# A change to a kernel

A Trainium2 kernel in raw Bass. Each change is traced through the code before it is run; then its result is given, and at the end why.

## The inputs

From the reference program:

~~~python
kernel_name = 'mk_decoder_preln_d1_seqx_r8_6795c0'
~~~

The reference program's inputs, by name, type and shape:

~~~text
x: float32 [128, 64, 128]
ctx_1024: float32 [128, 64, 128]
mask_BxS2_if1: int32 [128, 64]
L0_attn_Wq: float32 [128, 128]
L0_attn_Wk: float32 [128, 128]
L0_attn_Wv: float32 [128, 128]
L0_attn_Wo: float32 [128, 128]
L0_ffn_ln_scale: float32 [128]
L0_ffn_ln_bias: float32 [128]
L0_ffn_gate_w: float32 [8, 128]
L0_ffn_Wg: float32 [8, 128, 256]
L0_ffn_Wu: float32 [8, 128, 256]
L0_ffn_Wd: float32 [8, 256, 128]
L0_ffn_sWg: float32 [128, 256]
L0_ffn_sWu: float32 [128, 256]
L0_ffn_sWd: float32 [256, 128]
~~~

## The kernel

This version passes the check below. Parts that the changes do not touch are left out, as marked.

~~~python
import numpy as np
import concourse.bass as bass
from concourse import mybir
from contextlib import ExitStack
F32 = mybir.dt.float32
BF16 = mybir.dt.bfloat16
F32R = mybir.dt.float32r
I32 = mybir.dt.int32
ALU = mybir.AluOpType
ACT = mybir.ActivationFunctionType
AX = mybir.AxisListType.X
P = 128
SEQS, T, D = 128, 64, 128
TOKENS = SEQS * T
H, DH = 16, 8
HALF = DH // 2
# ... lines 17 to 19 left out
GS = GT * P // T
GN = GT * P
R, C = 8, 2
NP = GS // 2
RH = R // 2
PN = 2 * R * T
TQ = T // 2
QUARTERS = [(s, q) for s in range(2) for q in (0, TQ)]
E9 = DH + 1
SHARED_FROM = GROUPS + 2
BEHIND = 4
RING = 4
E, INTER, TOP = 8, 256, 2
CH = INTER // P
LN_EPS, DEN_EPS, TOP_EPS = 1e-5, 1e-6, 1e-5
SCALE = DH ** -0.5
# ... lines 36 to 40 left out
ROW = D + 2
# ... lines 42 to 46 left out
TILE_BITS = 7
C_STEPS = 21
X_FIRST = 4 * GT
B_LOADS = 4
# ... lines 51 to 57 stand in the diff
def shape_constants():
    c = np.zeros((P, CONST_N), np.float32)
    def part(name):
        return c[:, CONST_AT[name]:CONST_AT[name] + CONST[name]]
    p = np.arange(P)
    part("ident")[:] = np.eye(P)
    part("late")[:] = np.where((p % T)[:, None] < np.arange(T)[None, :], NEVER, 0.0)
    inv = np.float32(10000.0) ** (-np.arange(HALF, dtype=np.float32) / np.float32(HALF))
    ang = (p % T).astype(np.float32)[:, None] * inv[None, :].astype(np.float32)
# ... lines 67 to 73 stand in the diff
    part("region")[:] = np.arange(E)[None, :] * REGION
    n = np.arange(GT * TOP)
    part("place")[:] = p[:, None] + (n // TOP * P + n % TOP * TOKENS)[None, :]
    part("upto")[:] = np.tril(np.ones((E, E))).reshape(1, -1)
    part("tile")[:] = np.arange(TILE_MAX)[None, :]
    return c
def on(g):
    return not isinstance(g, int) or 0 <= g < GROUPS
def since(g, first):
    return not isinstance(g, int) or g >= first
def decoder_block(nc, x, ctx, mask, wq, wk, wv, wo, ln_scale, ln_bias, gate_w, wg, wu, wd, swg, swu, swd,
                  consts, out):
    routed = nc.dram_tensor("routed", [E * REGION + SPARE * P, ROW], F32, kind="Internal").ap()
    mixed = nc.dram_tensor("mixed", [TOP * TOKENS, D], F32, kind="Internal").ap()
    with ExitStack() as stack:
        def sb(name, shape, dt=F32):
            room_of[name] = -(-nc.sbuf_base // SB_ALIGN) * SB_ALIGN
            return stack.enter_context(nc.sbuf_tensor(name, shape, dt))
# ... lines 92 to 94 left out
        pair_x = stack.enter_context(nc.psum_tensor("pair_x", [P, PN], F32))
        pair_y = stack.enter_context(nc.psum_tensor("pair_y", [P, PN], F32))
        banks = [pair[:, n * 512:(n + 1) * 512] for pair in (pair_x, pair_y) for n in range(2)]\
            + [stack.enter_context(nc.psum_tensor(f"bank{n}", [P, 512], F32)) for n in range(4, 8)]
        A_O, B_O, FRONT0, FRONT1 = 4, 5, 6, 7
        S_UP, S_O = ((0, 1), (2, 3)), (4, 5)
        F_UP, F_HT, F_X, F_O = (0, 1, 2), (3, 4), 6, (5, 7)
        X = sb("X", [P, TILES, D])
        xfT = sb("xfT", [P, TOKENS])
        con = sb("con", [P, CONST_N])
        wqkvT = sb("wqkvT", [P, 3 * D])
        woT = sb("woT", [P, D])
# ... lines 107 to 109 left out
        shared_up_w = sb("shared_up_w", [P, 2, INTER])
        shared_down_w = sb("shared_down_w", [P, CH, D])
        shares = sb("shares", [P, P], BF16)
        before = sb("before", [P, P], BF16)
        ones = sb("ones", [P, P], BF16)
        never = sb("never", [P, C, T], BF16)
        query = sb("query", [P, T], BF16)
        minus_half = sb("minus_half", [P, GT])
# ... lines 118 to 125 stand in the diff
        a_nm = sb("a_nm", [P, GT])
        a_xn = sb("a_xn", [P, GT, D])
        a_xnT = sb("a_xnT", [P, GN])
        qk = sb("qk", [P, GT * 2 * D])
# ... lines 130 to 137 stand in the diff
        a_den = sb("a_den", [P, 2, R * C])
        a_rec = sb("a_rec", [P, 2, R * C])
        a_y = sb("a_y", [P, GT, D])
        a_yT = sb("a_yT", [P, GN])
        b_stat = sb("b_stat", [P, GT, 6])
# ... lines 143 to 145 left out
        b_xn = sb("b_xn", [P, GT, D])
        ctxP = sb("ctxP", [P, GT, D])
        ctxD = sb("ctxD", [P, GS, D])
        maskB = sb("maskB", [P, GN], I32)
        ctxT = sb("ctxT", [P, 2, GN])
        bias = sb("bias", [P, 2, GN], BF16)
        Kblk = sb("Kblk", [P, RING, 2, RH, T])
        Cblk = sb("Cblk", [P, 2, GS, 2, C, RH // 2, 2, E9])
        mx = sb("mx", [P, 2, 2 * R])
        Ex = sb("Ex", [P, 2, 2, 2, RH, T])
        ExT = sb("ExT", [P, 2, 2, R // 2, C, T])
        b_rec = sb("b_rec", [P, 2, R * C])
# ... lines 158 to 182 left out
        t_end = sb("t_end", [1, E])
        t_ge = Kblk[0:1].rearrange("p m s r n -> p (m s r n)")[:, 0:TILE_MAX * E].rearrange("p (n e) -> p n e", e=E)
        t_e = sb("t_e", [1, TILE_MAX])
        t_st = sb("t_st", [1, TILE_MAX])
# ... lines 187 to 193 stand in the diff
            .rearrange("p (m c n) -> p m c n", m=2, c=CH)
        WUP_N = E * 2 * INTER
        wup_hi = in_room_of("xfT", "wup_hi", [P, E, 2, INTER], F32R)
        wup_lo = in_room_of("KQ", "wup_lo", [P, E, 2, INTER], F32R)
        f_x = in_room_of("ExT", "f_x", [P, UNROLL, ROW], F32)
        f_xT_hi = in_room_of("phi", "f_xT_hi", [P, 3, P], F32R)
        f_xT_lo = in_room_of("qT", "f_xT_lo", [P, 3, P], F32R)
        s_x_hi = in_room_of("qk", "s_x_hi", [P, 2, GN], F32R)
        s_x_lo = in_room_of("rot", "s_x_lo", [P, 2, GN], F32R)
        shared_up_hi = in_room_of("a_xn", "shared_up_hi", [P, 2, INTER], F32R)
        shared_up_lo = in_room_of("a_xnT", "shared_up_lo", [P, 2, INTER], F32R)
        f_sg, f_h, f_hT = (room[:, n * 3 * INTER:(n + 1) * 3 * INTER].rearrange("p (m i) -> p m i", i=INTER)
                           for room, n in ((qk[:, :], 0), (rot[:, :], 0), (Am[:].rearrange("p m i s r n -> p (m i s r n)"), 0)))
        f_y = in_room_of("Ex", "f_y", [P, UNROLL, D], F32)
        y_in = Cblk[:].rearrange("p m b i c r q e -> p (m b i c r q e)")
# ... lines 209 to 215 stand in the diff
            c_ps c_posd c_hitd c_atd c_read c_idxd c_tick c_sc0 c_sc1
            t_ch t_done t_spare t_padded
            s_xh s_xl s_up s_si s_hd s_dn s_ac
            f_xT_ps f_xTd f_xTl w_hi w_lo f_up f_si f_hd f_hT_ps f_hTd f_dn f_yd
            y_ad y_sum y_st""".split()
        S = {n: stack.enter_context(nc.semaphore(n)) for n in names}
# ... lines 222 to 256 left out
        def _(sp):
# ... lines 258 to 265 left out
            def load_ctx(j):
                sp.dma_start(ctxP[:, :, :], ctx_p[:, group(j), :]).then_inc(S["b_in"], 16)
                for half in range(2):
                    sp.dma_start(ctxD[half * T:(half + 1) * T, :, :],
                                 ctx_v[:, bass.ds(j * GS, GS), :]).then_inc(S["b_in"], 16)
                sp.dma_start(maskB[:, :], mask[bass.ds(j * GS, GS), :].rearrange("b k -> (b k)")
                             .rearrange("(o n) -> o n", o=1).to_broadcast([P, GN])).then_inc(S["b_in"], 16)
# ... lines 273 to 276 left out
            sp.dma_start(shared_down_w[:, :, :], swd.rearrange("(c i) d -> i c d", c=CH)).then_inc(S["s_in"], 16)
# ... lines 278 to 282 left out
            with sp.Fori(1, GROUPS) as j:
# ... lines 284 to 286 left out
                sp.wait_ge(S["b_bi"], j)
                sp.wait_ge(S["b_cTd"], j)
                load_ctx(j)
            sp.wait_ge(S["a_s"], NP * GROUPS)
            sp.wait_ge(S["b_s"], NP * GROUPS)
            for n, w in enumerate((wg, wu)):
                sp.dma_start(wup[:, :, n, :], w.rearrange("e d i -> d e i")).then_inc(S["ffw_in"], 16)
# ... lines 294 to 328 left out
        def _(pe):
# ... lines 330 to 333 left out
            pe.transpose(banks[1][:, 0:E], b_xn[0:E, 0, :], ident[0:E, 0:E]).then_inc(S["set_ps"], 1)
            pe.wait_ge(S["set_z"], 1)
            pe.wait_ge(S["set_d"], SET_DVE)
            pe.matmul(banks[1][:, E:2 * E], rot[:, 0:P], rot[:, P:P + E], start=True, stop=True).then_inc(S["set_ps2"], 1)
            pe.wait_ge(S["set_cp"], 2)
            def a_norm_T(f, d):
# ... lines 340 to 342 left out
                elif since(f, 1):
                    pe.wait_ge(S["a_ph"], 2 * f)
                for t in range(GT):
                    ins = pe.transpose(banks[FRONT0][:, t * P:(t + 1) * P], a_xn[:, t, :], ident)
                ins.then_inc(S["a_xnT_ps"], 1)
            def a_project(f, h):
                if on(h):
                    pe.wait_ge(S["b_cTd"], h + 1)
                elif f >= 1:
                    pe.wait_ge(S["a_ph"], 2 * f)
                pe.wait_ge(S["a_xnTd"], f + 1)
                for m, bank in enumerate((FRONT1, FRONT0)):
                    for t in range(2):
                        n = 2 * m + t
                        ins = pe.matmul(banks[bank][:, t * 2 * D:(t + 1) * 2 * D], a_xnT[:, n * P:(n + 1) * P],
                                        wqkvT[:, 0:2 * D], start=True, stop=True)
                    ins.then_inc(S["a_qk_ps"], 1)
            def a_project_v(f):
                pe.wait_ge(S["a_qkd"], 2 * f + 1)
                for b in range(GS):
                    for c in range(C):
                        ins = pe.matmul(banks[FRONT1][c * T:(c + 1) * T, b * T:(b + 1) * T],
                                        a_xnT[:, b * T:(b + 1) * T],
                                        wqkvT[:, 2 * D:3 * D].rearrange("p (i c x) -> p c i x", i=2, c=C)[:, c],
                                        start=True, stop=True)
                ins.then_inc(S["a_v_ps"], 1)
            def turned_T(bank, a):
                v = rot[:, :].rearrange("p (t a d) -> p t a d", t=GT, a=2)
                w = phi[:, :].rearrange("p (t a d) -> p t a d", t=GT, a=2)
                for t in range(GT):
                    out_t = banks[bank][:, t * P:(t + 1) * P]
                    pe.matmul(out_t, v[:, t, a, :], ident, start=True, stop=False, is_transpose=True)
                    ins = pe.matmul(out_t, w[:, t, a, :], ident, start=False, stop=True, is_transpose=True)
                return ins
            def a_q_T(f, h, c):
# ... lines 378 to 381 left out
                elif on(h):
                    pe.wait_ge(S["a_x1"], h + 1)
                else:
                    pe.wait_ge(S["a_vd"], C * f + C)
                turned_T(FRONT1, 0).then_inc(S["a_qT_ps"], 1)
            def a_k_T(f, h, d):
                if on(d):
                    pe.wait_ge(S["c_read"], d + 1)
# ... lines 390 to 399 stand in the diff
                    pe.wait_ge(S["a_am"], NP * a + j)
                for i in range(2):
                    half = slice(i * T, (i + 1) * T)
# ... lines 403 to 415 stand in the diff
                    pe.wait_ge(S["a_yd"], 2 * a + 1)
                elif j == 0:
                    if not since(a, 1):
                        pe.wait_ge(S["set_cp"], 3)
                    pe.wait_ge(S["a_vd"], C * a + C)
                    if since(a, 1):
                        pe.wait_ge(S["a_yd"], 2 * a)
                num = banks[A_O][:, j % 2 * H * E9:(j % 2 + 1) * H * E9]\
                    .rearrange("p (i c r e) -> p i c r e", i=2, c=C, e=E9)
                for r in range(R):
                    for s, q in QUARTERS:
                        ins = pe.matmul(num[s * T + q:s * T + q + TQ, r // RH, :, r % RH, :],
                                        Am[:, j % 2, r // RH, s, r % RH, q:q + TQ],
                                        Vblk[:, par, 2 * j + s, r, :, :], start=True, stop=True)
                ins.then_inc(S["a_av"], 1)
            def a_out_T(h, f, d):
                pe.wait_ge(S["a_yd"], 2 * h + 2)
                if on(f):
                    pe.wait_ge(S["a_qkd"], 2 * f + 2)
                elif on(d):
                    pe.wait_ge(S["c_ch"], C_STEPS * d + 1)
                for t in range(GT):
                    ins = pe.transpose(banks[FRONT0][:, t * P:(t + 1) * P], a_y[:, t, :], ident)
                ins.then_inc(S["a_yT_ps"], 1)
            def a_out(h, f):
                if on(f):
                    pe.wait_ge(S["a_vd"], C * f + C)
                else:
                    pe.wait_ge(S["b_cTd"], h + 1)
                pe.wait_ge(S["a_yTd"], h + 1)
                for t in range(GT):
                    ins = pe.matmul(banks[FRONT1][:, t * D:(t + 1) * D], a_yT[:, t * P:(t + 1) * P], woT[:, :],
                                    start=True, stop=True)
                ins.then_inc(S["a_o"], 1)
# ... lines 450 to 456 stand in the diff
                    ins = pe.transpose(banks[FRONT1][:, b * P:(b + 1) * P], ctxP[:, b, :], ident)
                ins.then_inc(S["b_cT_ps"], 1)
            def b_norm_T(h, f):
                pe.wait_ge(S["b_xnd"], GT * h + GT)
                if on(f):
                    pe.wait_ge(S["a_ph"], 2 * f + 1)
# ... lines 463 to 489 stand in the diff
                    pe.wait_ge(S["a_am"], NP * a + a_j + 1)
                else:
                    pe.wait_ge(S["b_eTd"], NP * b + j)
                for s in range(2):
                    for rp in range(R // 2):
                        ins = pe.transpose(banks[s][:, rp * P:(rp + 1) * P],
                                           Ex[:, j % 2, rp // 2, s, rp % 2 * 2:rp % 2 * 2 + 2, :]
                                           .rearrange("p r n -> p (r n)"), ident)
                ins.then_inc(S["b_eT_ps"], 1)
            def b_values(b, j, par):
                pe.wait_ge(S["b_eTd"], NP * b + j + 1)
                if j == NP // 2:
                    pe.wait_ge(S["b_yd"], 2 * b + 1)
                elif j == 0:
                    pe.wait_ge(S["b_cb"], 4 * b + 4)
                    if since(b, 1):
                        pe.wait_ge(S["b_yd"], 2 * b)
                for n in range(R):
                    i, c, r = n // RH, n // 2 % C, n % 2
# ... lines 509 to 515 stand in the diff
            def c_norm_T(c, h, par):
                pe.wait_ge(S["c_xf"], GT * c + GT)
                if on(h):
                    pe.wait_ge(S["a_x1"], h + 1)
                for t in range(GT):
                    ins = pe.transpose(banks[FRONT1][:, t * P:(t + 1) * P], c_row[:, par, t, 0, 0:D], ident)
                ins.then_inc(S["c_xfT_ps"], 1)
            def c_logits(c, f, d):
                if on(f):
                    pe.wait_ge(S["a_ph"], 2 * f + 2)
# ... lines 526 to 528 left out
                for t in range(GT):
                    ins = pe.matmul(banks[FRONT0][:, t * E:(t + 1) * E], c_xfT[:, t * P:(t + 1) * P], gateT[:, :],
                                    start=True, stop=True)
                ins.then_inc(S["c_lg_ps"], 1)
            def c_positions(d, h):
                pe.wait_ge(S["c_seld"], d + 1)
                if on(h):
                    pe.wait_ge(S["a_yTd"], h + 1)
                bank = banks[FRONT0]
                pe.matmul(bank[:, 0:GT * E], before[:, :], c_sel[:, :, :].rearrange("p t e -> p (t e)"),
                          start=True, stop=False, skip_group_check=True)
                for t in range(GT - 1):
                    later = GT - 1 - t
                    pe.matmul(bank[:, (t + 1) * E:GT * E], ones[:, :],
                              c_sel[:, t:t + 1, :].to_broadcast([P, later, E]), start=False, stop=False,
                              skip_group_check=True)
# ... lines 545 to 548 left out
            def s_up(i):
                if i == 0:
                    pe.wait_ge(S["s_in"], 3 * 16)
                    pe.wait_ge(S["w_lo"], 1)
                    pe.wait_ge(S["a_yd"], 2 * GROUPS)
                    pe.wait_ge(S["b_eTd"], NP * GROUPS)
                pe.wait_ge(S["s_xl"], i + 1)
                for c in range(CH):
                    if i:
                        pe.wait_ge(S["s_hd"], CH * i + c - 1)
                    for m in range(2):
                        for n, (w_part, x_part) in enumerate(((shared_up_hi, s_x_hi), (shared_up_hi, s_x_lo),
# ... lines 561 to 564 left out
            def s_down(i):
                pe.wait_ge(S["s_hd"], CH * i + CH)
# ... lines 567 to 570 left out
                for t in range(GT):
                    for c in range(CH):
                        ins = pe.matmul(banks[S_O[i % 2]][:, t * D:(t + 1) * D], s_h[:, i % 2, c, t * P:(t + 1) * P],
                                        shared_down_w[:, c, :], start=(c == 0), stop=(c == CH - 1))
                ins.then_inc(S["s_dn"], 1)
            def step(s, par):
                f, a, h, b, c, d = s + 1, s, s - 1, s - 2, s - 3, s - BEHIND
                odd = 1 - par
# ... lines 579 to 586 stand in the diff
                        b_ctx_T(h, a)
                    if j == 0 and on(f):
                        a_norm_T(f, d)
                    if j == 1 and on(h):
# ... lines 591 to 598 stand in the diff
                        b_probs_T(last_b, last_j, a, j)
                    if j == (0 if s_is_last(s) else 2) and on(d):
                        c_positions(d, h)
                    shared(s, 2 * j)
# ... lines 603 to 625 left out
            pe.wait_ge(S["ffw_in"], (2 + CH) * 16)
            pe.wait_ge(S["w_lo"], 1 + E)
            pe.wait_ge(S["t_done"], 1)
            def tile_T(t, u):
# ... lines 630 to 633 left out
                pe.transpose(banks[F_X][:, 0:P], f_x[:, u, 0:D], ident).then_inc(S["f_xT_ps"], 1)
# ... lines 635 to 652 left out
            def tile_down(t, u, e):
# ... lines 654 to 657 left out
                for c in range(CH):
                    ins = pe.matmul(banks[F_O[n % 2]][:, 0:D], f_hT[:, u % 3, c * P:(c + 1) * P],
                                    wdn[:, bass.ds(e, 1), c, :].rearrange("p o d -> p (o d)"),
                                    start=(c == 0), stop=(c == CH - 1))
# ... lines 662 to 676 left out
        @block.scalar
        def _(act):
            act.wait_ge(S["set_ps"], 1)
            act.copy(wqkvT[:, :], banks[0][:, 0:3 * D]).then_inc(S["set_cp"], 1)
# ... lines 681 to 688 stand in the diff
                    act.activation(dst(t), src(t), ACT.Identity, bias=nm[:, t:t + 1], scale=rs[:, t:t + 1]).then_inc(s_xn, 1)
            def x_tile(i):
                return lambda t: X[:, bass.ds(i * GT + t, 1), :].rearrange("p o d -> p (o d)")
            def a_norm(f):
                if since(f, 1):
                    act.wait_ge(S["a_xnT_ps"], f)
                normalise(f, x_tile(f), a_rs, a_nm, lambda t: a_xn[:, t, :], S["a_rsd"], S["a_xnd"])
            def a_norm_evac(f):
                act.wait_ge(S["a_xnT_ps"], f + 1)
                act.copy(a_xnT[:, :], banks[FRONT0][:, :]).then_inc(S["a_xnTd"], 1)
            def a_qk_evac(f):
                if since(f, 1):
                    act.wait_ge(S["a_ph"], 2 * f)
                for m, bank in enumerate((FRONT1, FRONT0)):
                    act.wait_ge(S["a_qk_ps"], 2 * f + m + 1)
                    act.copy(qk[:, m * GN:(m + 1) * GN], banks[bank][:, :]).then_inc(S["a_qkd"], 1)
            def a_v_evac(f, par):
                if since(f, 2):
                    act.wait_ge(S["a_av"], NP * (f - 1))
                else:
                    act.wait_ge(S["set_z"], SET_ZERO)
                act.wait_ge(S["a_v_ps"], f + 1)
                for c in range(C):
                    rows = slice(c * T, (c + 1) * T)
                    act.copy(Vblk[rows, par, :, :, c, 0:DH],
                             banks[FRONT1][rows, :].rearrange("p (b r e) -> p b r e", r=R, e=DH))\
                        .then_inc(S["a_vd"], 1)
            def a_exp(f):
                for m, (bank, s_T) in enumerate(((FRONT1, S["a_qT_ps"]), (FRONT0, S["a_kT_ps"]))):
                    act.wait_ge(s_T, f + 1)
                    act.activation(qk[:, m * GN:(m + 1) * GN], banks[bank][:, :], ACT.Relu, scale=-1.0)\
# ... lines 720 to 732 stand in the diff
            def a_mask(a, j):
                act.wait_ge(S["a_s"], NP * a + j + 1)
                if since(a, 1) or j >= 2:
                    act.wait_ge(S["a_av"], NP * a + j - 1)
                act.activation(Am[:, j % 2].rearrange("p i s r n -> p (i s r n)"), pair_x[:, :], ACT.Relu)\
                    .then_inc(S["a_am"], 1)
            def b_context(h, par, i):
                act.wait_ge(S["b_in"], B_LOADS * 16 * (h + 1))
                if since(h, 2):
                    act.wait_ge(S["b_av"], NP * (h - 1))
                src = ctxD[:, :, :].rearrange("p b (i r q e) -> p i q b r e", i=2, q=2, e=DH)
                for q in range(2):
                    act.activation(Cblk[:, par, :, i, :, :, q, 0:DH].rearrange("p b c r e -> p b (c r) e"), src[:, i, q],
                                   ACT.Copy, scale=halves[:, q:q + 1])\
                        .then_inc(S["b_cb"], 1)
            def b_norm(h):
                if since(h, 1):
                    act.wait_ge(S["b_qT_ps"], h)
                normalise(h, x_tile(h), b_rs, b_nm, lambda t: b_xn[:, t, :], S["b_rsd"], S["b_xnd"])
            def b_norm_evac(h, par):
# ... lines 753 to 761 stand in the diff
                act.activation(probs, probs, ACT.Exp, scale=SCALE).then_inc(S["b_e"], 1)
            def b_probs_evac(b, j):
                act.wait_ge(S["b_eT_ps"], NP * b + j + 1)
                if since(b, 1) or j >= 2:
                    act.wait_ge(S["b_av"], NP * b + j - 1)
                act.copy(ExT[:, j % 2].rearrange("p s r c q -> p (s r c q)"), pair_x[:, :]).then_inc(S["b_eTd"], 1)
            def c_norm(c, par):
                if since(c, 2):
                    act.wait_ge(c_sc[par], 16 * TOP * GT // 2 * (c - par))
                normalise(c, x_tile(c), c_rs, c_nm, lambda t: c_row[:, par, t, 0, 0:D], S["c_rsd"], S["c_xf"])
            def c_norm_evac(c, par):
                act.wait_ge(S["c_xfT_ps"], c + 1)
                if since(c, 1):
                    act.wait_ge(S["c_lg_ps"], c)
                act.copy(c_xfT[:, :], banks[FRONT1][:, :]).then_inc(S["c_xfTd"], 1)
            def c_keep(c):
                act.wait_ge(S["c_xfTd"], c + 1)
                act.copy(xfT[:, bass.ds(c * GN, GN)], c_xfT[:, :]).then_inc(S["c_keep"], 1)
            def c_second_row(c, par):
                act.wait_ge(S["c_xf"], GT * c + GT)
                act.copy(c_row[:, par, :, 1, 0:D], c_row[:, par, :, 0, 0:D]).then_inc(S["c_cp"], 1)
            def c_exp(c):
                act.wait_ge(S["c_ch"], C_STEPS * c + 3)
                for t in range(GT):
                    act.activation(c_p[:, t, :], c_p[:, t, :], ACT.Exp, scale=-1.0, bias=c_m[:, t:t + 1]).then_inc(S["c_ex"], 1)
            def s_high(i):
                if i >= 2:
                    act.wait_ge(S["s_up"], CH * (i - 1))
                else:
                    act.wait_ge(S["a_ph"], 2 * GROUPS)
                act.wait_ge(S["c_keep"], i + 1)
                act.copy(s_x_hi[:, i % 2, :], xfT[:, i * GN:(i + 1) * GN]).then_inc(S["s_xh"], 1)
            def s_silu(i):
                for c in range(CH):
                    act.wait_ge(S["s_up"], i * CH + c + 1)
                    if i:
                        act.wait_ge(S["s_hd"], (i - 1) * CH + c + 1)
                    act.activation(s_sg[:, c, :], banks[S_UP[c][0]][:, :], ACT.Silu).then_inc(S["s_si"], 1)
            def step(s, par):
                e, f, a, h, b, c, d = s + 2, s + 1, s, s - 1, s - 2, s - 3, s - BEHIND
                odd = 1 - par
                for k in range(GS):
# ... lines 804 to 808 left out
                    if k == 5 and on(c):
                        c_norm_evac(c, odd)
# ... lines 811 to 815 left out
                        a_qk_evac(f)
                    if k == 2 and on(h):
                        a_out_evac(h)
                    if k == 3 and on(c):
# ... lines 820 to 827 stand in the diff
                        b_exp(b, j)
                    if k == 7 and on(c):
                        c_keep(c)
                        c_second_row(c, odd)
# ... lines 832 to 835 left out
                    if k in (2, 4) and on(h):
                        b_context(h, odd, k // 2 - 1)
                    if k == 2 and on(f):
                        a_v_evac(f, odd)
# ... lines 840 to 845 left out
            def tile_T_evac(t, u):
# ... lines 847 to 850 left out
                act.copy(f_xT_hi[:, u % 3, :], banks[F_X][:, 0:P]).then_inc(S["f_xTd"], 1)
            def tile_silu(t, u):
                act.wait_ge(S["f_up"], t * UNROLL + u + 1)
                act.activation(f_sg[:, u % 3, :], banks[F_UP[u % 3]][:, 0:INTER], ACT.Silu).then_inc(S["f_si"], 1)
            def tile_end(t, u):
                act.wait_ge(S["f_dn"], t * UNROLL + u + 1)
                act.activation(f_y[:, u, :], banks[F_O[(t * UNROLL + u) % 2]][:, 0:D], ACT.Copy, scale=f_x[:, u, D:D + 1]).then_inc(S["f_yd"], 1)
# ... lines 858 to 867 left out
        def _(pool):
            pool.memset(rot[:, 0:P], 1.0).then_inc(S["set_z"], 1)
            pool.memset(pad[:, :], 0.0).then_inc(S["set_z"], 1)
            pool.memset(shares[:, :], 1.0 / T).then_inc(S["set_z"], 1)
# ... lines 872 to 874 left out
            pool.memset(Vblk[:, :, :, :, :, :], 0.0).then_inc(S["set_z"], 1)
# ... lines 876 to 878 left out
            rows = row.rearrange("p (s r o) -> p s r o", s=1, o=1).to_broadcast([P, 2, RH, T])
# ... lines 880 to 896 left out
            def a_block(g, j, par):
                if j == 0:
                    pool.wait_ge(S["a_ph"], 2 * g + 1)
                if since(g, 1):
                    pool.wait_ge(S["a_s"], NP * (g - 1) + j + 1)
                build(Qblk, qT[:, par, :], j).then_inc(S["a_qb"], 1)
            def b_block(g, j, par):
                if j == 0:
                    pool.wait_ge(S["b_cTd"], g + 1)
                if since(g, 1):
                    pool.wait_ge(S["b_s"], NP * (g - 1) + j + 1)
                build(Kblk, ctxT[:, par, :], j).then_inc(S["b_kb"], 1)
            def b_bias(h, par):
                pool.tensor_scalar(bias[:, par, :], maskB[:, :], 0.0, MASKED, ALU.is_equal, ALU.mult)\
                    .then_inc(S["b_bi"], 1)
            def a_rope(f):
                pool.wait_ge(S["a_qkd"], 2 * f + 2)
                if since(f, 1):
                    pool.wait_ge(S["a_kT_ps"], f)
                src = qk[:, :].rearrange("p (n s f) -> p n s f", s=2, f=HALF)
                dst = phi[:, :].rearrange("p (n s f) -> p n s f", s=2, f=HALF)
# ... lines 918 to 934 left out
            def split_shared_weights():
                pool.wait_ge(S["s_in"], 3 * 16)
                pool.wait_ge(S["a_xnT_ps"], GROUPS)
                pool.wait_ge(S["a_vd"], C * GROUPS)
# ... lines 939 to 942 left out
            def split_weights(e):
                pool.wait_ge(S["ffw_in"], (2 + CH) * 16)
                pool.wait_ge(S["s_up"], CH * (WUP_N // GN))
                pool.tensor_copy(wup_hi[:, e, :, :], wup[:, e]).then_inc(S["w_hi"], 1)
                pool.wait_ge(S["w_hi"], e + 2)
                pool.tensor_tensor(wup_lo[:, e, :, :], wup[:, e], wup_hi[:, e, :, :], ALU.subtract).then_inc(S["w_lo"], 1)
            def step(s, par):
                e, f, a, h, b, c, d = s + 2, s + 1, s, s - 1, s - 2, s - 3, s - BEHIND
                odd = 1 - par
                for k in range(GS):
# ... lines 953 to 970 left out
                    if k in (6, 7) and on(f):
                        a_block(f, k - 6, odd)
                    if k < 2 and on(d - 1) and not s_is_last(s - 1):
                        c_scatter(d - 1, odd, k + 2)
# ... lines 975 to 979 left out
                    if isinstance(s, int) and s == GROUPS and k == GS - 1:
                        split_shared_weights()
                    if s_is_last(s):
                        for n in range(max(3 * (k - 2), 0), min(3 * (k - 1), E)):
                            split_weights(n)
            pool.wait_ge(S["set_z"], SET_ZERO - 1)
            rsqrt(0, a_rs, a_nm, S["a_ve"], S["a_pw"], S["a_rsd"])
            pool.wait_ge(S["con_in"], 16)
            for m in range(2):
                for c in range(C):
                    mark = halves[:, c:c + 1].rearrange("p (a o) -> p a o", o=1)
                    pool.tensor_copy(Vblk[:, m, :, :, c, DH], mark.to_broadcast([P, GS, R]))
                    for q in range(2):
                        mark = halves[:, q:q + 1].rearrange("p (a o) -> p a o", o=1)
                        ins = pool.tensor_copy(Cblk[:, m, :, :, c, :, q, DH],
                                               mark.rearrange("p (b i) r -> p b i r", i=1).to_broadcast([P, GS, 2, RH // 2]))
            ins.then_inc(S["set_z"], 1)
            steps(step)
            def tile_scatter(t, u):
                pool.wait_ge(S["f_yd"], t * UNROLL + u + 1)
                pool.indirect_dma_start(mixed[:, :],
                                        bass.IndirectOffsetOnAxis(ap=f_x[:, u, D + 1:D + 2].bitcast(I32), axis=0),
# ... lines 1002 to 1009 left out
        def _(dve):
            def statistics(i, src, stat, mv, rs, nm, s_st, s_ag, s_ve, s_xn):
# ... lines 1012 to 1014 left out
                if since(i, 1):
# ... lines 1016 to 1022 left out
            def x_tile(i):
                return lambda t: X[:, bass.ds(i * GT + t, 1), :].rearrange("p o d -> p (o d)")
            def a_statistics(f):
                dve.wait_ge(S["x_in2" if since(f, X_FIRST // GT) else "x_in1" if f else "x_in0"], 16)
# ... lines 1027 to 1034 stand in the diff
                                  cos.rearrange("p (o f) -> p o f", o=1).to_broadcast([P, n, HALF]), ALU.mult)\
                    .then_inc(S["a_r1"], 1)
            def a_feature(f, par):
# ... lines 1038 to 1044 stand in the diff
                dve.wait_ge(S["a_av"], NP * g + (m + 1) * (NP // 2))
                num = banks[A_O][:, 0:2 * H * E9].rearrange("p (t n e) -> p t n e", t=2, e=E9)
                dve.tensor_scalar(a_den[:, :, :], num[:, :, :, DH], DEN_EPS, None, ALU.max).then_inc(S["a_dn"], 1)
                dve.wait_ge(S["a_dn"], 2 * g + m + 1)
                dve.reciprocal(a_rec[:, :, :], a_den[:, :, :]).then_inc(S["a_rc"], 1)
                dve.wait_ge(S["a_rc"], 2 * g + m + 1)
                if m == 0 and since(g, 1):
                    dve.wait_ge(S["a_yT_ps"], g)
                dve.tensor_tensor(a_y[:, 2 * m:2 * m + 2, :].rearrange("p t (n e) -> p t n e", e=DH), num[:, :, :, 0:DH],
                                  a_rec[:, :, :].rearrange("p t (n o) -> p t n o", o=1).to_broadcast([P, 2, H, DH]),
                                  ALU.mult).then_inc(S["a_yd"], 1)
            def a_residual(h):
                dve.wait_ge(S["a_o"], h + 1)
                xs = X[:, group(h), :]
                dve.tensor_tensor(xs, xs, banks[FRONT1][:, :].rearrange("p (t d) -> p t d", t=GT), ALU.add)\
                    .then_inc(S["a_x1"], 1)
                dve.wait_ge(S["a_x1"], h + 1)
            def b_statistics(h):
                statistics(h, x_tile(h), b_stat, b_mv, b_rs, b_nm, S["b_st"], S["b_ag"], S["b_ve"], S["b_xnd"])
            def b_context(h, par):
                dve.wait_ge(S["b_cT_ps"], h + 1)
                dve.wait_ge(S["b_in"], B_LOADS * 16 * (h + 1))
                if since(h, 2):
                    dve.wait_ge(S["b_s"], NP * (h - 1))
                dve.scalar_tensor_tensor(ctxT[:, par, :], maskB[:, :], 0.0, banks[FRONT1][:, :], ALU.not_equal, ALU.mult)\
                    .then_inc(S["b_cTd"], 1)
            def b_shift(b, j):
                dve.wait_ge(S["b_s"], NP * b + j + 1)
                scores = pair_y[:, :].rearrange("p (r n) -> p r n", n=T)
                dve.tensor_reduce(mx[:, j % 2, :], scores, AX, ALU.max).then_inc(S["b_mx"], 1)
                dve.wait_ge(S["b_mx"], NP * b + j + 1)
                if since(b, 1) or j >= 2:
                    dve.wait_ge(S["b_eT_ps"], NP * b + j - 1)
                dve.tensor_tensor(Ex[:, j % 2].rearrange("p i s r n -> p (i s r) n"), scores,
                                  mx[:, j % 2, :].rearrange("p (r o) -> p r o", o=1).to_broadcast([P, 2 * R, T]),
                                  ALU.subtract).then_inc(S["b_sb"], 1)
            def b_divide(g, m):
                dve.wait_ge(S["b_av"], NP * g + (m + 1) * (NP // 2))
                num = banks[B_O][:, 0:2 * H * E9].rearrange("p (t n e) -> p t n e", t=2, e=E9)
                dve.reciprocal(b_rec[:, :, :], num[:, :, :, DH]).then_inc(S["b_rc"], 1)
# ... lines 1085 to 1142 left out
            def c_index(d, par):
                dve.wait_ge(S["c_ps"], d + 1)
                bank = banks[FRONT0]
# ... lines 1146 to 1148 left out
                dve.tensor_tensor(c_base[:, :], c_base[:, :], bank[:, GT * E:(GT + 1) * E], ALU.add).then_inc(S["c_read"], 1)
# ... lines 1150 to 1188 left out
            def s_low(i):
                if i >= 2:
                    dve.wait_ge(S["s_up"], CH * (i - 1))
# ... lines 1192 to 1194 left out
            def s_hidden(i):
                for c in range(CH):
                    dve.wait_ge(S["s_si"], i * CH + c + 1)
# ... lines 1198 to 1204 left out
            def step(s, par):
                e, f, a, h, b, c, d = s + 2, s + 1, s, s - 1, s - 2, s - 3, s - BEHIND
                odd = 1 - par
# ... lines 1208 to 1257 left out
            dve.memset(pad[:, D + 1:D + 2].bitcast(I32), NOWHERE).then_inc(S["set_d"], 1)
            dve.wait_ge(S["con_in"], 16)
            dve.tensor_copy(before[:, :], const("before")).then_inc(S["set_d"], 1)
            dve.tensor_copy(never[:, :, :], late.rearrange("p (o n) -> p o n", o=1).to_broadcast([P, C, T]))\
                .then_inc(S["set_d"], 1)
            dve.tensor_tensor(query[:, :], ident[:, 0:T], ident[:, T:2 * T], ALU.add).then_inc(S["set_d"], 1)
            dve.tensor_copy(c_base[:, :], const("region")).then_inc(S["set_d"], 1)
            dve.tensor_copy(c_place[:, :, :].rearrange("p t n -> p (t n)"), const("place")).then_inc(S["set_d"], 1)
# ... lines 1266 to 1268 left out
            dve.tensor_scalar(rot[:, P:P + E], banks[1][:, 0:E], lnp[:, 1:2], None, ALU.mult).then_inc(S["set_d"], 1)
# ... lines 1270 to 1282 left out
            def hidden_evac(t, u):
                dve.wait_ge(S["f_hT_ps"], t * UNROLL + u + 1)
                dve.tensor_copy(f_hT[:, u % 3, :], banks[F_HT[(t * UNROLL + u) % 2]][:, 0:INTER]).then_inc(S["f_hTd"], 1)
# ... lines 1286 to 1291 left out
            for i in range(GROUPS):
# ... lines 1293 to 1295 left out
                dve.tensor_tensor(xs, xs, y_in[:, u * GN:(u + 1) * GN], ALU.add).then_inc(S["y_ad"], 1)
                dve.wait_ge(S["y_ad"], i + 1)
                dve.tensor_tensor(xs, xs, y_in2[:, u * GN:(u + 1) * GN], ALU.add).then_inc(S["y_sum"], 1)
# ... lines 1299 to 1319 left out
~~~

## The check

Each version is built for the chip and then run in the instruction-level simulator with its race detector on. The run must end, and the outputs must be finite and agree with the reference within bounds. A version can fail by a data race, a semaphore race, a deadlock, NaN or inf, wrong values, a read of memory that it has not written, or a refusal by the build. The simulator fills memory that was never written with NaN and refuses most reads of bytes that still belong to an earlier tile.

## Change 1, to the kernel above

~~~diff
--- before.py
+++ after.py
@@ -51,7 +51,7 @@
 SET_ZERO, SET_DVE = 9, 8
 Y_RING = 4
 SB_ALIGN = 32
-CONST = {"ident": P, "late": T, "cos": HALF, "turn": C * HALF, "row": RH, "quarter": C, "half": C, "order": E, "before": P,
+CONST = {"ident": P, "late": T, "cos": HALF, "turn": C * HALF, "row": RH, "half": C, "order": E, "before": P,
          "region": E, "place": GT * TOP, "upto": E * E, "tile": TILE_MAX}
 CONST_AT = dict(zip(CONST, np.cumsum([0, *CONST.values()])[:-1].tolist()))
 CONST_N = sum(CONST.values())
@@ -67,7 +67,6 @@
     part("cos")[:] = np.cos(ang)
     part("turn")[:] = np.concatenate([-np.sin(ang), np.sin(ang)], axis=1)
     part("row")[:] = (p // DH % RH)[:, None] == np.arange(RH)[None, :]
-    part("quarter")[:] = (p // (DH * RH) % C)[:, None] == np.arange(C)[None, :]
     part("half")[:] = (p // T)[:, None] == np.arange(C)[None, :]
     part("order")[:] = np.arange(E, 0, -1)[None, :]
     part("before")[:] = p[:, None] < p[None, :]
@@ -118,8 +117,8 @@
         epsilon = sb("epsilon", [P, GT])
         def const(name):
             return con[:, CONST_AT[name]:CONST_AT[name] + CONST[name]]
-        ident, late, cos, turn, row, quarters, halves, order = (
-            const(n) for n in ("ident", "late", "cos", "turn", "row", "quarter", "half", "order"))
+        ident, late, cos, turn, row, halves, order = (
+            const(n) for n in ("ident", "late", "cos", "turn", "row", "half", "order"))
         a_stat = sb("a_stat", [P, GT, 6])
         a_mv = sb("a_mv", [P, GT, 2])
         a_rs = sb("a_rs", [P, GT])
@@ -130,8 +129,8 @@
         rot = sb("rot", [P, GT * 2 * D])
         phi = sb("phi", [P, GT * 2 * D])
         qT = sb("qT", [P, 2, GN])
-        KQ = sb("KQ", [P, 2, 2, GS, C, T])
-        Kc, Qc = KQ[:, 0], KQ[:, 1]
+        KQ = sb("KQ", [P, E * 2 * INTER])
+        Kt, Qt = (KQ[:, n * 2 * GN:(n + 1) * 2 * GN].rearrange("p (m n) -> p m n", m=2) for n in range(2))
         Vblk = sb("Vblk", [P, 2, GS, R, C, E9])
         Qblk = sb("Qblk", [P, RING, 2, RH, T])
         Am = sb("Am", [P, 2, 2, 2, RH, T])
@@ -187,7 +186,7 @@
         t_pad = sb("t_pad", [1, E], I32)
         t_expert = sb("t_expert", [1, TILE_MAX], I32)
         t_row = sb("t_row", [1, TILE_MAX], I32)
-        wup = KQ[:, :, :, :, :, :].rearrange("p a m b c n -> p (a m b c n)").rearrange("p (e m i) -> p e m i", e=E, m=2)
+        wup = KQ[:, :].rearrange("p (e m i) -> p e m i", e=E, m=2)
         wdn = Qblk[:].rearrange("p m s r n -> p (m s r n)").rearrange("p (e c d) -> p e c d", e=E, c=CH)
         s_sg = phi[:, :].rearrange("p (c n) -> p c n", c=CH)
         s_h = Vblk[:, :, :, :, :, :].rearrange("p m b r c e -> p (m b r c e)")[:, 0:2 * CH * GN]\
@@ -209,7 +208,7 @@
         y_in2 = Kblk[:].rearrange("p m s r n -> p (m s r n)")
         names = """w_in x_in0 x_in1 x_in2 con_in s_in ffw_in set_z set_ps set_cp set_ps2 set_d
             a_st a_ag a_ve a_pw a_rsd a_xnd a_xnT_ps a_xnTd a_qk_ps a_qkd a_v_ps a_vd a_r2 a_r1 a_mn a_ex a_ph
-            a_qT_ps a_kT_ps a_kcd a_qb a_s a_am a_av a_dn a_rc a_yd a_yT_ps a_yTd a_o a_x1
+            a_qT_ps a_kT_ps a_qb a_s a_am a_av a_dn a_rc a_yd a_yT_ps a_yTd a_o a_x1
             b_st b_ag b_ve b_pw b_rsd b_xnd b_qT_ps b_qcd b_in b_cT_ps b_cTd b_bi b_kb b_cb b_s b_mx b_sb
             b_e b_eT_ps b_eTd b_av b_rc b_qt b_yd
             c_st c_ag c_ve c_pw c_rsd c_xf c_cp c_v1 c_v2 c_ve2 c_rsd2 c_xfT_ps c_xfTd c_keep c_lg_ps c_ch c_ex c_seld
@@ -390,10 +389,10 @@
                 elif on(h):
                     pe.wait_ge(S["a_yTd"], h + 1)
                 turned_T(FRONT0, 1).then_inc(S["a_kT_ps"], 1)
-            def a_scores(a, j, par):
+            def a_mask_first(a, j):
                 pe.wait_ge(S["a_qb"], NP * a + j + 1)
                 if j == 0:
-                    pe.wait_ge(S["a_kcd"], C * a + C)
+                    pe.wait_ge(S["a_ph"], 2 * a + 2)
                 if since(a, 2) and not (isinstance(a, int) and NP * (a - 2) + j < 2):
                     pe.wait_ge(S["b_eTd"], NP * (a - 2) + j - 1)
                 elif not (isinstance(a, int) and a == 0 and j == 0):
@@ -403,13 +402,40 @@
                     pe.matmul(banks[i][:, :].rearrange("p (r n) -> p r n", n=T), never[half].rearrange("p c n -> p (c n)"),
                               query[half, :].rearrange("p (o n) -> p o n", o=1).to_broadcast([T, 2 * RH, T]),
                               start=True, stop=False)
+            def b_mask_first(b, j, par):
+                pe.wait_ge(S["b_kb"], NP * b + j + 1)
+                if j == 0:
+                    pe.wait_ge(S["b_qcd"], b + 1)
+                    pe.wait_ge(S["b_bi"], b + 1)
+                if not (isinstance(b, int) and b == 0 and j == 0):
+                    pe.wait_ge(S["b_sb"], NP * b + j)
+                for i in range(2):
+                    half = slice(i * T, (i + 1) * T)
+                    keys = bias[half, par, 2 * j * T:2 * (j + 1) * T].rearrange("p (s r n) -> p s r n", s=2, r=1)\
+                        .to_broadcast([T, 2, RH, T])
+                    pe.matmul(banks[2 + i][:, :].rearrange("p (s r n) -> p s r n", s=2, r=RH), shares[half, :], keys,
+                              start=True, stop=False)
+            def quarter_scores(first_bank, stationary, moving, j, s, q, half, par):
+                rows = slice(q * DH * RH, (q + 1) * DH * RH)
+                return pe.matmul(banks[first_bank + q // C][half * T:(half + 1) * T, s * RH * T:(s + 1) * RH * T],
+                                 stationary[rows, par, (2 * j + s) * T:(2 * j + s + 1) * T], moving[rows, j, s, :, :],
+                                 start=False, stop=(s == 1))
+            def scores(a, b, j, par):
+                if on(a):
+                    a_mask_first(a, j)
+                if on(b):
+                    b_mask_first(b, j, par)
                 for s in range(2):
-                    for i in range(2):
-                        half = slice(i * T, (i + 1) * T)
-                        ins = pe.matmul(banks[i][:, s * RH * T:(s + 1) * RH * T],
-                                        Kc[half, par, 2 * j + s, :, :].rearrange("p c n -> p (c n)"),
-                                        Qblk[half, j, s, :, :], start=False, stop=(s == 1))
-                ins.then_inc(S["a_s"], 1)
+                    for q in range(2 * C):
+                        if on(a):
+                            ins_a = quarter_scores(0, Kt, Qblk, j, s, q, q % C, par)
+                    for q in range(2 * C):
+                        if on(b):
+                            ins_b = quarter_scores(2, Qt, Kblk, j, s, q, 1 - q % C, par)
+                if on(a):
+                    ins_a.then_inc(S["a_s"], 1)
+                if on(b):
+                    ins_b.then_inc(S["b_s"], 1)
             def a_values(a, j, par):
                 pe.wait_ge(S["a_am"], NP * a + j + 1)
                 if j == NP // 2:
@@ -450,7 +476,7 @@
             def b_ctx_T(h, a):
                 pe.wait_ge(S["b_in"], B_LOADS * 16 * (h + 1))
                 if not isinstance(h, int) or h >= 1:
-                    pe.wait_ge(S["b_qcd"], C * h)
+                    pe.wait_ge(S["b_qcd"], h)
                 else:
                     pe.wait_ge(S["a_ph"], 2 * a + 1)
                 for b in range(GS // 2):
@@ -463,27 +489,6 @@
                 for t in range(GT):
                     ins = pe.transpose(banks[FRONT1][:, t * P:(t + 1) * P], b_xn[:, t, :], ident)
                 ins.then_inc(S["b_qT_ps"], 1)
-            def b_scores(b, j, par):
-                pe.wait_ge(S["b_kb"], NP * b + j + 1)
-                if j == 0:
-                    pe.wait_ge(S["b_qcd"], C * b + C)
-                    pe.wait_ge(S["b_bi"], b + 1)
-                if not (isinstance(b, int) and b == 0 and j == 0):
-                    pe.wait_ge(S["b_sb"], NP * b + j)
-                for i in range(2):
-                    half = slice(i * T, (i + 1) * T)
-                    keys = bias[half, par, 2 * j * T:2 * (j + 1) * T].rearrange("p (s r n) -> p s r n", s=2, r=1)\
-                        .to_broadcast([T, 2, RH, T])
-                    pe.matmul(banks[2 + i][:, :].rearrange("p (s r n) -> p s r n", s=2, r=RH), shares[half, :], keys,
-                              start=True, stop=False)
-                for s in range(2):
-                    k = 2 * j + s
-                    for i in range(2):
-                        half = slice(i * T, (i + 1) * T)
-                        ins = pe.matmul(banks[2 + i][:, s * RH * T:(s + 1) * RH * T],
-                                        Qc[half, par, k, :, :].rearrange("p c n -> p (c n)"), Kblk[half, j, s, :, :],
-                                        start=False, stop=(s == 1))
-                ins.then_inc(S["b_s"], 1)
             def b_probs_T(b, j, a, a_j):
                 pe.wait_ge(S["b_e"], NP * b + j + 1)
                 if on(a):
@@ -509,7 +514,7 @@
                     at = j % 2 * H * E9 + n * 2 * E9
                     for s, q in QUARTERS:
                         ins = pe.matmul(banks[B_O][s * T + q:s * T + q + TQ, at:at + 2 * E9],
-                                        ExT[:, j % 2, s, 2 * i + r, c, q:q + TQ],
+                                        ExT[:, j % 2, s, 2 * i + r, 1 - c, q:q + TQ],
                                         Cblk[:, par, 2 * j + s, i, c, r, :, :].rearrange("p q e -> p (q e)"),
                                         start=True, stop=True)
                 ins.then_inc(S["b_av"], 1)
@@ -579,8 +584,7 @@
                 for j in range(NP):
                     last_b, last_j = pair_before(b, j)
                     older_b, older_j = pair_before(last_b, last_j)
-                    if on(a):
-                        a_scores(a, j, par)
+                    scores(a, b, j, par)
                     if on(older_b):
                         b_values(older_b, older_j, par if j > 1 else odd)
                     if j == 0 and on(h):
@@ -591,8 +595,6 @@
                         a_out_T(h, f, d)
                     if j == 2 and on(c):
                         c_norm_T(c, h, odd)
-                    if on(b):
-                        b_scores(b, j, par)
                     if j == 1 and on(f):
                         a_project_v(f)
                     if on(last_b):
@@ -681,8 +683,6 @@
             act.copy(woT[:, :], banks[0][:, 3 * D:4 * D]).then_inc(S["set_cp"], 1)
             act.wait_ge(S["set_ps2"], 1)
             act.mul(gate_sum[:, :], banks[1][:, E:2 * E], -1.0).then_inc(S["set_cp"], 1)
-            def by_sequence(bank):
-                return banks[bank][:, :].rearrange("p (b n) -> p b n", n=T)
             def normalise(i, src, rs, nm, dst, s_rs, s_xn):
                 act.wait_ge(s_rs, i + 1)
                 for t in range(GT):
@@ -720,13 +720,6 @@
                         .then_inc(S["a_mn"], 1)
                 act.wait_ge(S["a_mn"], 2 * f + 2)
                 act.activation(qk[:, :], qk[:, :], ACT.Exp, scale=-1.0).then_inc(S["a_ex"], 1)
-            def a_k_spread(f, par):
-                act.wait_ge(S["a_ph"], 2 * f + 2)
-                if since(f, 2):
-                    act.wait_ge(S["a_s"], NP * (f - 1))
-                for c in range(C):
-                    act.activation(Kc[:, par, :, c, :], rot[:, 0:GN].rearrange("p (b n) -> p b n", n=T), ACT.Copy,
-                                   scale=quarters[:, c:c + 1]).then_inc(S["a_kcd"], 1)
             def a_out_evac(h):
                 act.wait_ge(S["a_yT_ps"], h + 1)
                 act.copy(a_yT[:, :], banks[FRONT0][:, :]).then_inc(S["a_yTd"], 1)
@@ -753,9 +746,7 @@
                 act.wait_ge(S["b_qT_ps"], h + 1)
                 if since(h, 2):
                     act.wait_ge(S["b_s"], NP * (h - 1))
-                for c in range(C):
-                    act.activation(Qc[:, par, :, c, :], by_sequence(FRONT1), ACT.Copy, scale=quarters[:, c:c + 1])\
-                        .then_inc(S["b_qcd"], 1)
+                act.copy(Qt[:, par, :], banks[FRONT1][:, :]).then_inc(S["b_qcd"], 1)
             def b_exp(b, j):
                 act.wait_ge(S["b_sb"], NP * b + j + 1)
                 probs = Ex[:, j % 2].rearrange("p i s r n -> p (i s r n)")
@@ -820,8 +811,6 @@
                         c_norm(c, odd)
                     if k == 5 and on(f):
                         a_exp(f)
-                    if k == 7 and on(f):
-                        a_k_spread(f, odd)
                     if k == 7 and on(h):
                         b_norm_evac(h, odd)
                     if k % 2 and on(b):
@@ -1027,8 +1016,6 @@
                 statistics(f, x_tile(f), a_stat, a_mv, a_rs, a_nm, S["a_st"], S["a_ag"], S["a_ve"], S["a_xnd"])
             def a_rotate(f):
                 dve.wait_ge(S["a_qkd"], 2 * f + 2)
-                if since(f, 1):
-                    dve.wait_ge(S["a_kcd"], C * f)
                 n = GT * 2 * H * 2
                 dve.tensor_tensor(rot[:, :].rearrange("p (n f) -> p n f", f=HALF),
                                   qk[:, :].rearrange("p (n f) -> p n f", f=HALF),
@@ -1038,7 +1025,8 @@
                 dve.wait_ge(S["a_ex"], f + 1)
                 if since(f, 2):
                     dve.wait_ge(S["a_qb"], NP * (f - 1))
-                for m, (bank, dst) in enumerate(((FRONT1, qT[:, par, :]), (FRONT0, rot[:, 0:GN]))):
+                    dve.wait_ge(S["a_s"], NP * (f - 1))
+                for m, (bank, dst) in enumerate(((FRONT1, qT[:, par, :]), (FRONT0, Kt[:, par, :]))):
                     dve.scalar_tensor_tensor(dst, banks[bank][:, :], 0.0, qk[:, m * GN:(m + 1) * GN], ALU.max, ALU.add)\
                         .then_inc(S["a_ph"], 1)
             def a_divide(g, m):
~~~

### Trace

1. The hunks in order.
 - `CONST` loses "quarter"; the `shape_constants` line and the `quarters` name go too.
 - `KQ` changes from [P,2,2,GS,C,T] to [P, E*2*INTER]; `Kc`, `Qc` become `Kt`, `Qt`, each [P,2,GN]. `wup` is a new view of `KQ`.
 - Semaphore `a_kcd` is dropped from the names.
 - PE: `a_scores` and `b_scores` become `a_mask_first`, `b_mask_first`, `quarter_scores` and `scores`, on banks 0 to 3. `b_ctx_T` waits `b_qcd` at h. `b_values` reads `ExT[..., 1 - c, ...]`. In `step`, b's scores move up beside a's.
 - ACT: `a_k_spread` and `by_sequence` go; `b_norm_evac` becomes one copy into `Qt`.
 - DVE: `a_rotate` loses its `a_kcd` wait; `a_feature` writes `Kt` and waits `a_s`.

2. Sizes. GS = GT*128/64 = 2*GT and NP = GS/2 = 4 (k runs to 7, RING = 4), so GS = 8, GT = 4, GN = 512. The old `KQ` held 2*2*8*2*64 = 4096 floats per partition; the new one holds 8*2*256 = 4096. The room is equal, so `wup_lo` in the room of "KQ" still fits. `Kt` is columns 0..1023 and `Qt` 1024..2047, each split in two parities of 512. `wup` spans all 4096 with e=8, m=2, i=256. Space does not grow.

3. Shape of the new matmul. `rows` = q*32..q*32+32, since DH*RH = 8*4. The stationary is `Kt[rows, par, (2j+s)*64 : +64]`, so K=32, M=64. The moving operand `Qblk[rows, j, s, :, :]` is 32 partitions by 4*64 = 256. The output is `banks[first + q//2][half*64 : +64, s*256 : +256]`, 64 by 256. Row tiles 0/32/64/96 and column starts 0/64 are the allowed starts. For q=0,1,2,3 the a banks are 0,0,1,1 with half 0,1,0,1.

4. Do the old contents agree? The old `Kc` scaled by `quarters[:, c]`, with (p//32 % 2)==c, so output rows c*64.. held heads of quarter c in half i. Bank i, rows c, thus summed only over rows of quarter 2i+c. New: q = 2i+c, bank i, half c for a. Same mapping. `Qblk` is built by `build` with the `row` mask over p//8 % 4, which picks r inside a 32-row quarter. The product is the same.

5. For b, half is `1 - q % C`, so quarter c lands on rows (1-c)*64. The scores then sit at swapped query halves. `Ex` rows p carry c swapped, and the transpose gives ExT[key, rp, p] whose column is (c', q). Reading `1 - c` restores it. Head n has i=n//4, c=n//2%2, r=n%2; `2*i + r` picks the head pair.

6. Does the mask for b survive the swap? `shares[half]` is constant 1/T and `keys` vary only on the free dimension, so every row receives the same bias; row swapping changes nothing. For a, the mask stationary is `never` repeated over c, symmetric as before, and a is not swapped.

7. In `b_values` the ExT partitions are rp's two r times keys: the transposed block is [128 queries by (r,n)], giving partitions (r_low, n). The output rows and `Cblk` with q marking partition halves do not depend on c's place in ExT, only on head. The change is consistent.

8. PSUM collision question: do two row tiles write one bank × quadrant together? The Trainium skill's PSUM page says that TensorE writes from different row tiles into one bank × quadrant at once collide, while different quadrants of one bank do not. It also says, in the quoted tiling guide, that different row tiles may not access the same bank at the same time and that column tiles may on disjoint partitions. Order for s=0: a q=0 (row 0, bank 0, rows 0-63), q=1 (row 32, bank 0, rows 64-127), q=2 (row 64, bank 1, rows 0-63), q=3 (row 96, bank 1, rows 64-127), then b: q=0 (row 0, bank 2, rows 64-127), q=1 (row 32, bank 2, rows 0-63), q=2 and q=3 on bank 3.
 Within one bank, q=0 and q=1 are in different quadrants (0-1 against 2-3), which the measured rule says is clean. At s=1 each bank × quadrant is met again by the same row tile. So no bank × quadrant sees two row tiles among the quarter products.

9. The mask matmuls run first: `never[half]` has K=64, at row 0 or 64, over all 128 columns, bank i. Bank 0 gets row rows 0-63, then quarters at row 0 and 32, both inside that row group; bank 1 likewise row 64 and then 64, 96. The quarter at rows 32-63 shares array rows with the mask's 64-row tile, so the two occupy the same cells and cannot run as disjoint tiles. For b, `shares[half]` follows the same pattern. The old code ran K=64 tiles into the same banks.

10. Accumulation bits. The mask uses start=True over all 512 columns and all 128 partitions, setting bits. Quarters use start=False and add. Stop on s==1 comes for each quadrant pair at columns 256..511; columns 0..255 get no stop, as the old loop did, where `stop=(s == 1)` also fell on the second half only. The stop flag has no effect on hardware. One group per bank region is opened by the mask, and the group is closed by two separate partial products, so whether a group check objects to partial closing is settled by no printed line; `skip_group_check` appears only in `c_positions`, whose groups are irregular. The old stop covered half the columns with full partitions.

11. Waits on completion. `ins_a` is the q=3 matmul at s=1 and `ins_b` is b's. The tensor-engine page of the Trainium skill states that matmuls complete in program order, so one increment on the last covers all earlier. `a_s` and `b_s` each rise once per j, as before. When on(a) is false `ins_a` is not used.

12. Deadlock question from moving b up. `scores(a,b,j)` waits `b_sb >= NP*b+j`, `b_kb`, `b_qcd`, `b_bi`, and at a: `b_eTd >= NP*(a-2)+j-1`. With b=a-2 at j=0 that is the previous step's item 3 minus one, i.e. pair index 4b-2 done: ACT's copy of it follows `b_probs_T` one pair earlier. `b_sb >= 4b+j`: DVE subtract of pair j-1, needing `b_s` of pair j-1 (issued one trip earlier), `b_mx`, and `b_eT_ps >= 4b+j-2`, issued at trip j-1 through `b_probs_T(last_b,last_j)`. All precede. `b_probs_T` of trip j-1 waits `b_e` for pair j-2 and `a_am >= 4a+j`; `a_am` for j-1 needs `a_s` from trip j-1 and `a_av` two back. No loop. `b_qcd >= b+1` comes from step h=b, one step earlier at k=7; `b_kb` is Pool's, one step earlier or this one, gated by `b_s` of group b-1.

13. Can the removed position hurt others? `b_values(older)`, `b_ctx_T`, `a_norm_T` and so on now follow b's scores; the added wait on them is only `b_sb` of pair j-1. DVE's `b_shift` order in lines 1208 to 1257 is left out. If DVE put before `b_shift(b,j-1)` an operation needing PE work now behind scores(j), it would stop. Such PE work within trip j (for example `a_norm_T`, `c_norm_T`) would have to serve DVE work queued before the shift of pair j-1; in the old order several of these were also issued before `b_scores(j)`. For DVE, candidates include `b_divide` (waits `b_av` from `b_values(older)` at j), `b_context` (`b_cT_ps` at j=0), and `c_index` (`c_ps` at j=2, which came after b_scores already). The unseen lines decide; nothing printed shows such an order.

14. Overwrites. `Kt[par]` for f is written by DVE after `a_s >= NP*(f-1)`, i.e. groups through f-2 scored, the last reader of that parity. `a_ph` is incremented after each half; PE waits `a_ph >= 2a+2`, covering both. `qT` writes keep the `a_qb` wait. `Qt[par]` waits `b_s >= NP*(h-1)`, groups through h-2. `b_ctx_T` reuses FRONT1 after `b_qcd >= h`, which is group h-1's single copy: one increment each, right.

15. Does removing `a_kcd` in `a_rotate` leave `rot` exposed? `rot` was last read by `a_k_spread` from `rot[:,0:GN]`; now only `turned_T` reads what `a_rotate` writes to `rot`. `a_rotate(f)` waits `a_qkd >= 2f+2`, whose FRONT0 copy follows `a_project(f)`, issued on PE after group f-1's `turned_T` pair, which complete in order. So `rot` is free. At f=0, `rot` held set-up values; `set_ps2` precedes on PE too. `a_feature` previously wrote `rot`; it now does not.

16. `qk` relation: `a_qk_evac(f)` waits `a_ph >= 2f`, unchanged. `wup` load waits `a_s` and `b_s >= NP*GROUPS`, covering all readers of `Kt` and `Qt`; their writers precede those reads. `wup_lo` in the room of `KQ` waits as before. `s_x_lo` in `rot`: its unseen waits in `s_low` are unchanged, and `rot` has fewer accessors.

17. Forecast. Dtypes agree: F32 for `Kt`, `Qblk`; legality holds. The riskiest access is DVE's write of `Kt[:, par, :]`, closed by `dve.wait_ge(S["a_s"], NP * (f - 1))`. Residual risk is a group check's treatment of the partial groups, row tiles sharing a bank in different quadrants, and the hidden DVE order. The version is expected to pass.

Verdict before the run: it passes the check (chance of passing: 76 in 100).

### Result

The version passed the check. It also gave the right result on a Trainium2 chip.

## Why change 1 passed

A near version failed with a data race:

~~~text
PsumBankConflict: PSUM bank conflict (core 0): PE WRITE(pair_x) and the earlier PE WRITE(pair_x) both use PSUM bank 0, partitions 64-95, and nothing orders them: the earlier instruction is PE instruction #50 and engine PE is only synchronized with PE instructions through #46. PSUM collision: two Tensor Engine matmuls from different row tiles (stationary operands at SBUF partitions 32 and 0, tiling mode 32x64) write the same PSUM bank quadrant (partitions 64-127 and 64-127) without ordering. The PE array runs different row tiles of one tiling mode concurrently; on trn2 this is NRT error 1004 (PSUM_COLLISION) at 4 or more fp32 columns per matmul and silently wrong sums at 1-2 columns.
[cut]
~~~

From that version to this one (the hunks that bear on the fault; 7 others are left out):

~~~diff
--- before.py
+++ after.py
@@ -417,9 +416,9 @@
                     pe.matmul(banks[2 + i][:, :].rearrange("p (s r n) -> p s r n", s=2, r=RH), shares[half, :], keys,
                               start=True, stop=False)
-            def quarter_scores(first_bank, stationary, moving, j, s, q, par):
-                rows, half = slice(q * DH * RH, (q + 1) * DH * RH), (q + s) % C
+            def quarter_scores(first_bank, stationary, moving, j, s, q, half, par):
+                rows = slice(q * DH * RH, (q + 1) * DH * RH)
                 return pe.matmul(banks[first_bank + q // C][half * T:(half + 1) * T, s * RH * T:(s + 1) * RH * T],
                                  stationary[rows, par, (2 * j + s) * T:(2 * j + s + 1) * T], moving[rows, j, s, :, :],
-                                 start=False, stop=True, skip_group_check=True)
+                                 start=False, stop=(s == 1))
             def scores(a, b, j, par):
                 if on(a):
@@ -430,8 +429,8 @@
                     for q in range(2 * C):
                         if on(a):
-                            ins_a = quarter_scores(0, Kt, Qblk, j, s, q, par)
+                            ins_a = quarter_scores(0, Kt, Qblk, j, s, q, q % C, par)
                     for q in range(2 * C):
                         if on(b):
-                            ins_b = quarter_scores(2, Qt, Kblk, j, 1 - s, q, par)
+                            ins_b = quarter_scores(2, Qt, Kblk, j, s, q, 1 - q % C, par)
                 if on(a):
                     ins_a.then_inc(S["a_s"], 1)
~~~

The easiest place to break was the output half of each 32-row product in `quarter_scores`. The passing call gives `q % C` for a and `1 - q % C` for b, and neither depends on `s`. In bank 0, q=0 (stationary at partition 0) writes partitions 0-63 for both s, and q=1 (partition 32) writes 64-127 for both. Bank 1 repeats this at 64 and 96; banks 2 and 3 have the halves swapped. Each bank quadrant therefore meets one 32-row tile.

The near version has `half = (q + s) % C`. In bank 0, q=1 at s=0 writes 64-127 from partition 32, and q=0 at s=1 writes 64-127 from partition 0. This is likely the reported pair: the message gives bank 0, partitions 32 and 0, mode 32x64 and partitions 64-127, but not the source lines.

The rule is in the message and the PSUM page: TensorE writes from different row tiles of one tiling mode into one bank quadrant need ordering. Different columns do not help: the two products just named lie in columns 0-255 (s=0) and 256-511 (s=1) of the bank. The 64-row mask products are of another tiling mode. With b's half swapped, `1 - c` in the `ExT` read restores the heads.

The trace in hindsight. Step 8 decided it: it listed row tile, bank and rows at s=0, noted that s=1 brings the same row tile to each bank quadrant, and found that no bank quadrant meets two row tiles. Its "which the measured rule says is clean" goes too far: the PSUM page's clean runs on different quadrants of one bank were of two different engines, not of two row tiles. Three other steps have a false detail. Step 12 says `b_eT_ps >= 4b+j-2` is "issued at trip j-1". That count covers pairs through j-3, and pair j-3 is transposed in trip j-2; the earlier trip leaves the no-deadlock finding intact. Step 13 says that the added wait is "only `b_sb` of pair j-1", but `b_mask_first` also waits `b_kb` in every trip, and `b_qcd` and `b_bi` at j=0; step 12 had covered these. Step 5's "Head n" is a pair of heads: `n` runs over R = 8 for 16 heads, and each product writes `2 * E9` columns.

Step 15's PE order rests on left-out lines, though printed waits give it: `a_qk_evac` waits `a_ph` at 2f, and `a_ph` follows `a_exp`, which waits for both turned transposes. Step 13 rested on hidden DVE order. The pass settles that doubt and step 10's group-check doubt. The chip run agrees for row tiles sharing a bank in different quadrants.

To carry over. When 64-row products are split into 32-row tiles, list stationary start partition, bank and output partitions over every loop index, and check that no bank quadrant receives two row tiles of one tiling mode without ordering, even at different columns.
